# A change to a kernel

A Trainium2 kernel in raw Bass. Each change is traced through the code before it is run; then its result is given, and at the end why.

## The inputs

From the reference program:

~~~python
kernel_name = 'mk_gnn_preln_d4_gnn_r16_a83d61'
~~~

The reference program's inputs, by name, type and shape:

~~~text
x: float32 [3125, 128]
src: int32 [50000]
dst: int32 [50000]
edge_weight: float32 [50000]
L0_gnn_W0: float32 [128, 64]
L0_gnn_b0: float32 [64]
L0_gnn_W1: float32 [128, 64]
L0_gnn_b1: float32 [64]
L0_gnn_fc0: float32 [64, 1]
L0_gnn_bf0: float32 [1]
L0_gnn_fc1: float32 [64, 1]
L0_gnn_bf1: float32 [1]
L1_gnn_W_lin: float32 [128, 128]
L1_gnn_b_lin: float32 [128]
L1_gnn_W_att: float32 [256, 4]
L1_gnn_b_att: float32 [4]
L2_gnn_Wq1: float32 [128, 512]
L2_gnn_bq1: float32 [512]
L2_gnn_Wk1: float32 [128, 512]
L2_gnn_bk1: float32 [512]
L2_gnn_Wv1: float32 [128, 512]
L2_gnn_bv1: float32 [512]
L2_gnn_Ws1: float32 [128, 512]
L2_gnn_bs1: float32 [512]
L2_gnn_Wq2: float32 [512, 256]
L2_gnn_bq2: float32 [256]
L2_gnn_Wk2: float32 [512, 256]
L2_gnn_bk2: float32 [256]
L2_gnn_Wv2: float32 [512, 256]
L2_gnn_bv2: float32 [256]
L2_gnn_Ws2: float32 [512, 128]
L2_gnn_bs2: float32 [128]
L3_gnn_ln_gamma: float32 [128]
L3_gnn_ln_beta: float32 [128]
L3_gnn_W: float32 [128, 256]
L3_gnn_b: float32 [128]
~~~

## The kernel

This version passes the check below. Parts that the changes do not touch are left out, as marked.

~~~python
import concourse.bass as bass
from concourse import mybir
from contextlib import ExitStack
class Steps:
    def __init__(self, eng, sem, i, per, first=0):
        self.eng, self.sem, self.start, self.per, self.n = eng, sem, i * per + first, per, 0
    def did(self, ins):
        self.n += 1
        ins.then_inc(self.sem, 1)
    def link(self, ins):
        self.did(ins)
        self.eng.wait_ge(self.sem, self.start + self.n)
    def end(self):
        assert self.n == self.per, (self.n, self.per)
def gnn_stack(nc, a, out):
    f32, bf16, i32 = mybir.dt.float32, mybir.dt.bfloat16, mybir.dt.int32
    ALU, ACT, AX = mybir.AluOpType, mybir.ActivationFunctionType, mybir.AxisListType.X
    ds = bass.ds
    x_in, src_in, dst_in, w_in = a["x"], a["src"], a["dst"], a["edge_weight"]
    P, F = 128, 128
    N, E = x_in.shape[0], src_in.shape[0]
    NB = -(-N // P)
# ... lines 23 to 25 left out
    J = 400
    EP = E // J
    HU = 8
# ... lines 29 to 34 left out
    TP = T + 1 + (P * J - E) // P
# ... lines 36 to 39 left out
    NG = J // HU
    NS = 5
    JQ = J // 4
    assert EP * J == E and CH * CB == NB and NG % NS == 0 and NG % 2 == 0 and G * U >= (E + NB * (P - 1)) // P
    ctx = ExitStack()
    with ctx:
        def sb(name, shape, dt=f32):
            return ctx.enter_context(nc.sbuf_tensor(name, shape, dt))
        def sem(name):
            return ctx.enter_context(nc.semaphore(name))
        def dram(name, shape, dt=f32):
            return nc.dram_tensor(name, shape, dt, kind="Internal").ap()
        RW = (3, 2)
        rec_dram = [dram("rec_by_src", [P * TP, RW[0]]), dram("rec_by_dst", [P * TP, RW[1]])]
        loT_dram = [dram("loT_src", [J, P], bf16), dram("loT_dst", [J, P], bf16)]
        relT_dram = [dram("relT_by_src", [T, P], bf16), dram("relT_by_dst", [T, P], bf16)]
        dloT_dram = dram("dloT_by_src", [T, P], bf16)
        pos_dram = dram("softmax_by_position", [T * P, 8])
        t_v0 = dram("t_v0", [NP, F])
        t_v1 = dram("t_v1", [NP, 65])
        t_xl = dram("t_xl", [NP, 140])
        t_h2 = dram("t_h2", [NP, F])
        t_k2 = dram("t_k2", [NP, 256])
        t_v2 = dram("t_v2", [NP, 256])
        t_h3 = dram("t_h3", [NP, F])
        rows_h2 = dram("rows_of_h2_by_position", [P, T * F])
        x = sb("x_nodes", [P, NB, F])
        acc = sb("acc", [P, NB, 512])
        big = sb("big", [P, NB, 512])
        h2T = sb("h2T", [P, NP])
        rec = [sb("rec_s", [P, T, RW[0]]), sb("rec_d", [P, T, RW[1]])]
        blk = [sb("block_of_tile_s", [P, T], i32), sb("block_of_tile_d", [P, T], i32)]
        alpha = sb("alpha", [P, T, 4])
        ident = sb("ident", [P, P])
        iota_f = sb("iota_f", [P, P])
        pidx = sb("pidx", [P, 1])
        WORK = 11264
        work = sb("work", [P, WORK])
        zero_s = sb("zero_s", [P, P], bf16)
        def view(base, at, shape, dt=f32):
            n = 1
            for s in shape:
                n *= s
            words = n if dt in (f32, i32) else n // 2
            v = base[:, at:at + words]
            if dt != f32:
                v = v.bitcast(dt)
            if len(shape) == 2:
                v = v.rearrange("p (a b) -> p a b", a=shape[0])
            if len(shape) == 3:
                v = v.rearrange("p (a b c) -> p a b c", a=shape[0], b=shape[1])
            return v
        def carve(at, shape, dt=f32):
            return view(work, at, shape, dt)
        accf = acc[:, :, :].rearrange("p a b -> p (a b)")
        bigf = big[:, :, :].rearrange("p a b -> p (a b)")
        ring = carve(0, [U, F])
        ring140 = carve(0, [U, 140])
        ring256 = carve(0, [U, 256])
        oh = carve(4480, [2 * HU, P])
        ohm = carve(6528, [2 * HU, P], bf16)
        ohTb = carve(7552, [2, HU * P], bf16)
        w3b = carve(8576, [T, 3], bf16)
        wrest = carve(9216, [T])
        zero_b = carve(9664, [512], bf16)
        l0_small = carve(9920, [6, 32])
        relB = carve(10240, [2, HU * P], bf16)
        ohT = carve(8192, [2, HU * P])
        ohTq = carve(4480, [2, HU * P], bf16)
        ohw = carve(4480, [4, 512])
        prod = carve(5504, [4, 512])
        ohv = carve(8192, [2 * HU, P])
        mixed = carve(10240, [4, P])
        ohTr = carve(0, [2, HU * P], bf16)
        ohTd = carve(2048, [2, HU * P], bf16)
        dloB = carve(4096, [2, HU * P], bf16)
        ohhi1 = carve(5120, [2, HU * 26])
        pick1 = carve(5568, [HU * 104])
        looked = sb("looked", [P, 2, HU * 4])
        relw = sb("relw", [P, 2, HU, 5])
        base_hi = carve(3200, [2, HU * 25], bf16)
        base_lo = carve(3456, [2, HU * 25], bf16)
# ... lines 122 to 128 stand in the diff
        kI, oI = bigf[:, 0:J].bitcast(i32), bigf[:, J:2 * J].bitcast(i32)
        wF = bigf[:, 2 * J:3 * J]
        tI = bigf[:, 3 * J:4 * J].bitcast(i32)
        loF = [bigf[:, (4 + o) * J:(5 + o) * J] for o in (0, 1)]
        hiF = [bigf[:, (6 + o) * J:(7 + o) * J] for o in (0, 1)]
        rowI = [bigf[:, (8 + o) * J:(9 + o) * J].bitcast(i32) for o in (0, 1)]
        recE = [bigf[:, (10 + 3 * o) * J:(10 + 3 * o + RW[o]) * J].rearrange("p (j w) -> p j w", w=RW[o]) for o in (0, 1)]
        padb = bigf[:, 17 * J:18 * J]
        t0 = 18 * J
        iotaT = bigf[:, t0:t0 + T]
        flagT = bigf[:, t0 + T:t0 + 2 * T]
        mapI = [bigf[:, t0 + (2 + o) * T:t0 + (3 + o) * T].bitcast(i32) for o in (0, 1)]
        relF = bigf[:, t0 + 4 * T:t0 + 5 * T]
        dloF = bigf[:, t0 + 5 * T:t0 + 6 * T]
        dI = bigf[:, t0 + 6 * T:t0 + 7 * T].bitcast(i32)
        o1 = t0 + 7 * T
        relTs = view(bigf, o1, [4, P], bf16)
        dloTs = view(bigf, o1 + 256, [4, P], bf16)
        loTs = view(bigf, o1 + 1024, [4, P], bf16)
        o2 = o1 + 1280
        bval = bigf[:, o2:o2 + 26]
        til = bigf[:, o2 + 64:o2 + 64 + NB]
        tilI = bigf[:, o2 + 96:o2 + 96 + NB].bitcast(i32)
        end_ = bigf[:, o2 + 128:o2 + 128 + NB]
        jump = bigf[:, o2 + 160:o2 + 160 + NB]
        endc = bigf[:, o2 + 224:o2 + 225]
        posf = bigf[:, o2 + 256:o2 + 256 + NB]
        flag0 = bigf[:, o2 + 288:o2 + 289]
        lower = bigf[:, o2 + 320:o2 + 320 + P]
        ones = bigf[:, o2 + 448:o2 + 448 + P]
        assert o2 + 576 <= NB * 512
        pre = accf[:, 0:1 + NB * J]
        counts = pre[:, 1:1 + NB * J].rearrange("p (b t) -> p b t", t=J)
        before_tile = pre[:, 0:NB * J].rearrange("p (b t) -> p b t", t=J)
        f0 = 1 + NB * J + 3
        fill = [accf[:, f0:f0 + TP * RW[0]], accf[:, f0 + TP * RW[0]:f0 + TP * (RW[0] + RW[1])]]
        assert f0 + TP * 5 <= NB * 512
        sc_idx = sb("sc_idx", [P, NS * HU], i32)
        sc_rec = [sb("sc_rec_s", [P, NS * HU, RW[0]]), sb("sc_rec_d", [P, NS * HU, RW[1]])]
        idx_slot = sb("idx_slot", [P, U], i32)
        node_pos = sb("node_pos", [P, NB], i32)
        deg = [sb("degree_out", [P, NB]), sb("degree_in", [P, NB])]
        dhiF = h2T[:, 512:512 + T]
        XR = 4 * P
        keep = accf[:, 0:XR + 1]
        brk = accf[:, 514:514 + XR + 1]
        lead = accf[:, 1028:1028 + XR]
        notlead = accf[:, 1540:1540 + XR]
        trail = accf[:, 2052:2052 + XR]
        nottrail = accf[:, 2564:2564 + XR]
        tot = view(accf, 3076, [4, XR])
        pw = view(accf, 5124, [4, XR])
        run = view(accf, 7172, [4, XR])
        keyR = accf[:, 9220:9220 + XR]
        keyS = accf[:, 9732:9732 + T]
        rows = accf[:, 10148:10148 + 12 * (TQ + 1)].rearrange("p (n r) -> p n r", n=12)
        padk = accf[:, 11408:11408 + T]
        shown = carve(0, [XR, 8])
        hs = carve(0, [CB, F])
        xc = carve(640, [CB, F])
        sq = carve(1280, [CB, F])
        hT = carve(1920, [CN])
        vs = carve(2560, [CB, F])
        h_all, hn_all, msg_all = (accf[:, n * NP:(n + 1) * NP].rearrange("p (b f) -> p b f", f=F) for n in range(3))
        bst = view(accf, 3 * NP, [NB, 6])
        mean_var = view(accf, 3 * NP + 160, [NB, 2])
        dev, inv, shift = (accf[:, 3 * NP + 224 + 32 * n:3 * NP + 224 + 32 * n + NB] for n in range(3))
        st = sb("st", [P, 64])
        ps = ctx.enter_context(nc.psum_tensor("ps", [P, 8, 512], f32))
        psf = ps[:, :, :].rearrange("p a b -> p (a b)")
        psum_blocks = psf[:, 0:NP].rearrange("p (b f) -> p b f", f=P)
        node1 = sb("node1", [P, NB, 16])
        node12 = sb("node12", [P, NB, 3, 4], bf16)
        node11 = sb("node11", [P, NB, 3, 4], bf16)
        sums = sb("sums", [P, NB, 4])
        tmN = sb("tmN", [P, NB])
        rest = view(accf, 12000, [NB, 4])
        pE = sb("pE", [P, 2, HU, 4])
        zE = sb("zE", [P, 2, HU, 4])
        aS = sb("aS", [P, 2 * HU, 4])
# ... lines 209 to 281 left out
        def table_rows(t, i):
            return t[ds(i * CN, CN), :].rearrange("(b p) f -> p b f", p=P)
# ... lines 284 to 330 left out
        def loaded_blocks(engine, o, i, h):
            return [b for c in (0, QU) for b in nc.values_load_multi_w_load_instructions(
                blk[o][0:1, ds(i * U + h * HU + c, QU)], engines=[engine], min_val=0, max_val=NB - 1,
                skip_runtime_bounds_check_because="the sort counts block ends and takes the minimum with NB - 1")[1]]
        def tiles_of(i, h):
            return ds(i * U + h * HU, HU)
# ... lines 337 to 350 left out
        def bases_of(i, s):
            return before_tile[:, :, ds(i * 2 * HU + s * HU, HU)].rearrange("p b k -> p k b")
        @block.sync
        def _(sp):
            sp.wait_ge(s_pad, 1)
            sp.dma_start(kI[0:EP, :], src_in.rearrange("(p j) -> p j", j=J)).then_inc(s_key, 16)
            sp.dma_start(oI[0:EP, :], dst_in.rearrange("(p j) -> p j", j=J)).then_inc(s_key, 16)
            sp.dma_start(wF[0:EP, :], w_in.rearrange("(p j) -> p j", j=J)).then_inc(s_key, 16)
# ... lines 359 to 363 left out
            def key_rows(o):
                sp.wait_ge(ph("keyT_written"), 16 * o + 16)
                with sp.Fori(0, NG // 2) as i:
                    for s in (0, 1):
                        sp.wait_ge(ph("key_rows_used"), o * NG + i * 2 + s + 1)
                        at = ds(i * 2 * HU + s * HU, HU)
# ... lines 370 to 456 left out
            def rows_out(i, h):
                sp.wait_ge(s_gath[h], gathered("L2A", i))
                sp.sem_inc(s_gate, 1)
                sp.dma_start(rows_h2[:, ds((i * U + h * HU) * F, HU * F)].rearrange("p (k f) -> p k f", f=F),
                             ring[:, h * HU:(h + 1) * HU, :]).then_inc(s_rows[h], 16)
            def rows_in(i, h):
                sp.wait_ge(ph("ring_free"), RING["L2C"] * G * S4 + half_no(i, h) + 1)
                sp.sem_inc(s_gate, 1)
                sp.dma_start(ring[:, h * HU:(h + 1) * HU, :],
                             rows_h2[:, ds((i * U + h * HU) * F, HU * F)].rearrange("p (k f) -> p k f", f=F)).then_inc(s_rows[h], 16)
# ... lines 467 to 500 left out
            def values_out(i, blocks):
                sp.wait_ge(ph("node_filled"), FILLED["late"] + i + 1)
                sp.sem_inc(s_gate, 1)
                sp.dma_start(t_v2[ds(i * 2 * P, blocks * P), :].rearrange("(b p) f -> p b f", p=P),
# ... lines 505 to 529 left out
        def _(pool):
            nc.gpsimd.memset(ident[:, :], 0.0).then_inc(s_cst, 1)
            nc.gpsimd.memset(lower, 1.0).then_inc(s_cst, 1)
            nc.gpsimd.iota(iota_f[:, :], [[1, P]], base=0, channel_multiplier=0, allow_small_or_imprecise_dtypes=True).then_inc(s_cst, 1)
# ... lines 534 to 536 left out
            nc.gpsimd.iota(padb, [[3, J]], base=T * P - EP, channel_multiplier=1, allow_small_or_imprecise_dtypes=True).then_inc(s_cst, 1)
# ... lines 538 to 546 left out
            def scatter(o):
                def slots(i, h, free):
# ... lines 549 to 555 left out
                    nc.gpsimd.tensor_copy(sc_idx[:, at], rowI[o][:, ds(j, HU)]).then_inc(s_cp, 1)
                    nc.gpsimd.tensor_copy(sc_rec[o][:, at, :], recE[o][:, ds(j, HU), :]).then_inc(s_cp, 1)
# ... lines 558 to 602 left out
                        gate(sig(name, "_product"), nth(name, i, h) - S4 + 3)
                    fetch(h, range(0, QU))
                    if nxt:
                        slots(*nxt, again)
                    fetch(h, range(QU, HU))
                slots(0, 0, r > 0)
                for h in range(S4):
                    half(0, h, (0, h + 1) if h < S4 - 1 else (1, 0), r > 0 or h == S4 - 1)
                with pool.Fori(1, G - 1) as i:
                    for h in range(S4):
                        half(i, h, (i, h + 1) if h < S4 - 1 else (i + 1, 0), True)
                for h in range(S4):
                    half(G - 1, h, (G - 1, h + 1) if h < S4 - 1 else None, True)
            gate(s_filled, 32)
            scatter(0)
            gate(s_rec, 16)
            gate(ph("node_rows"), ROWS["n0"] + 16 * CH)
            gate(ph("rows_ready"), 2 * NG)
            gathers("L0h1", 0, t_v0, 128, ring)
            gate(ph("v1_table"), 16)
            gathers("L0h2", 0, t_v1, 65, ring)
            scatter(1)
            gate(ph("pos_written"), 16)
            for b in range(NB):
                nc.gpsimd.indirect_dma_start(
                    node1[:, b, 4:12], None, pos_dram,
                    bass.IndirectOffsetOnAxis(ap=node_pos[:, b:b + 1], axis=0)).then_inc(s_sc[b // CB], 16)
            gate(ph("xl_table"), 16 + 16 * NS)
            gathers("L1C", 1, t_xl, 140, ring140)
            gate(ph("node_rows"), ROWS["n2"] + 16 * CH)
            gathers("L2A", 1, t_h2, F, ring)
            gate(ph("sm_back"), 4)
            nc.gpsimd.memset(accf[:, 0:HALF_ACC], 0.0).then_inc(ph("L2C_zeroed"), 1)
            def tile_weights(i, h):
                s = h % 2
                nc.gpsimd.tensor_copy(relw[:, s, :, 0:1], rec[1][:, tiles_of(i, h), 1:2]).then_inc(ph("L2C_weights"), 1)
                nc.gpsimd.tensor_copy(relw[:, s, :, 1:5], alpha[:, tiles_of(i, h), :]).then_inc(ph("L2C_weights"), 1)
            def last_head(i, h, nxt):
                s = h % 2
                m = half_no(i, h)
                gate(ph("L2C_weights"), m * 2 + 2)
                for k in range(HU):
                    if k == 4 and nxt:
                        gate(ph("L2C_product"), m * HU + 4)
                        tile_weights(*nxt)
                    if k in OTHERS:
                        gate(ph("L2C_product"), m * HU + k + 1)
                        nc.gpsimd.tensor_scalar(ohw[:, k % 4, 3 * P:4 * P], iota_f[:, :], relw[:, s, k, 0:1],
                                                relw[:, s, k, 4:5], ALU.is_equal, ALU.mult).then_inc(ph("L2C_helped"), 1)
            tile_weights(0, 0)
            with pool.Fori(0, G - 1) as i:
                for h in range(S4):
                    last_head(i, h, (i, h + 1) if h < S4 - 1 else (i + 1, 0))
            for h in range(S4):
                last_head(G - 1, h, (G - 1, h + 1) if h < S4 - 1 else None)
            gate(ph("node_rows"), ROWS["n2b"] + 16 * CH)
            gate(ph("stage_free"), FREE["n2b"])
            gathers("L2D", 1, t_k2, 256, ring256)
            gate(ph("scored"), SCORED["L2D"])
            gate(ph("v2_table"), 16 * G)
            gathers("L2F", 1, t_v2, 256, ring256)
            gate(ph("node_rows"), ROWS["n3"] + 16 * CH)
            gathers("L3", 1, t_h3, F, ring)
        @block.vector
        def _(dve):
            V = nc.vector
            flow = Steps(dve, ph("flow"), 0, 0)
            link = flow.link
            def bc(v, n):
                return v.unsqueeze(len(v.shape)).to_broadcast(list(v.shape) + [n])
            link(V.memset(kI, NP))
            link(V.memset(oI, NP))
            link(V.memset(wF, 0.0))
            link(V.memset(fill[0], 0.0))
            link(V.memset(fill[1], 0.0))
            V.memset(bv4[:, :, :], 0.0)
            V.memset(fill[0].rearrange("p (t w) -> p t w", w=RW[0])[:, :, 1], -1.0)
            V.memset(fill[1].rearrange("p (t w) -> p t w", w=RW[1])[:, :, 1], -1.0).then_inc(s_pad, 1)
            V.memset(x[:, NFULL, :], 0.0).then_inc(s_xz, 1)
            link(V.memset(zero_s[:, :], 0.0))
# ... lines 683 to 694 stand in the diff
                link(V.tensor_copy(recE[o][:, :, 0].bitcast(i32), other))
                if o == 0:
                    link(V.tensor_copy(recE[0][:, :, 2], wF))
            def high_one_hots(o, i, s):
                return V.tensor_tensor(ohhi[:, s, :].rearrange("p (k b) -> p k b", b=NB),
                                       bc(hiF[o][:, ds(i * 2 * HU + s * HU, HU)], NB),
                                       bval[:, 0:NB].unsqueeze(1).to_broadcast([P, HU, NB]), ALU.is_equal)
            def count_tiles(o):
# ... lines 703 to 710 stand in the diff
                dve.sem_inc(ph("sort_steps"), 1)
                dve.wait_ge(ph("prefix"), o + 1)
                link(V.tensor_scalar(tilI, ps[:, 7, 0:NB], float(P - 1), None, ALU.add))
                link(V.tensor_single_scalar(tilI, tilI, 7, ALU.arith_shift_right))
                link(V.tensor_copy(til, tilI))
                link(V.tensor_tensor_scan(end_, til, til, 0.0, ALU.add, ALU.max))
                link(V.tensor_tensor(posf, end_, til, ALU.subtract))
                link(V.scalar_tensor_tensor(posf, posf, float(P), ps[:, 6, 0:NB], ALU.mult, ALU.add))
                link(V.tensor_tensor(jump[:, 0:NB - 1], posf[:, 1:NB], posf[:, 0:NB - 1], ALU.subtract))
                link(V.tensor_tensor(jump[:, 0:NB - 1], jump[:, 0:NB - 1], deg[o][:, 0:NB - 1], ALU.subtract))
                dve.wait_ge(ph("counts_kept"), (o + 1) * NG + 2)
                link(V.tensor_tensor(counts[:, 0:NB - 1, J - 1], counts[:, 0:NB - 1, J - 1], jump[:, 0:NB - 1], ALU.add))
                link(V.tensor_copy(pre[:, 0:1], posf[:, 0:1]))
                link(V.tensor_tensor(counts[:, 0, 0:1], counts[:, 0, 0:1], posf[:, 0:1], ALU.add))
                link(V.tensor_tensor_scan(pre[:, 1:1 + NB * J], pre[:, 1:1 + NB * J], pre[:, 1:1 + NB * J], 0.0, ALU.add, ALU.max))
                dve.sem_inc(ph("sort_steps"), 1)
                if o == 0:
                    link(V.tensor_scalar(node_pos[:, :], posf, float(T * P - 1), None, ALU.min))
                link(V.tensor_tensor(til, end_, ident[:, 0:NB], ALU.mult))
                link(V.tensor_reduce(endc, til, AX, ALU.add))
                link(V.tensor_scalar(flagT, iotaT, endc[:, 0:1], None, ALU.is_ge))
                dve.sem_inc(ph("sort_steps"), 1)
            def rows_of_edges(o):
                def low(i, s):
                    g = o * NG + i * 2 + s
                    dve.wait_ge(s_rowsB[s], (o * (NG // 2) + i + 1) * 16)
                    dve.wait_ge(ph("found"), g + 1)
                    V.tensor_scalar(ohTl[:, s, :], loB[:, s, :], pidx[:, 0:1], None, ALU.is_equal).then_inc(ph("key_rows_used"), 1)
                def high(i, s):
                    g = o * NG + i * 2 + s
                    dve.wait_ge(ph("base_high"), g + 1)
                    high_one_hots(o, i, s)
                    V.tensor_tensor(base_lo[:, s, :].rearrange("p (k b) -> p k b", b=NB), bases_of(i, s),
                                    base_hi[:, s, :].rearrange("p (k b) -> p k b", b=NB), ALU.subtract).then_inc(ph("base_low"), 1)
                def mask(i, s):
                    g = o * NG + i * 2 + s
                    dve.wait_ge(ph("compared"), g + 1)
                    V.tensor_tensor(earlier[:, s, :].rearrange("p (k e) -> p k e", e=P), psf[:, s * 1024:s * 1024 + HU * P].rearrange("p (k e) -> p k e", e=P),
                                    lower.unsqueeze(1).to_broadcast([P, HU, P]), ALU.mult).then_inc(ph("masked"), 1)
                def then(i, s):
                    g = o * NG + i * 2 + s
                    pos, posI = small[:, s, 8:16], small[:, s, 16:24].bitcast(i32)
                    low_, high_ = small[:, s, 24:32].bitcast(i32), small[:, s, 32:40].bitcast(i32)
                    v = lk[:, s, :].rearrange("p (k b) -> p k b", b=NB)
                    dve.wait_ge(ph("found"), g + 3)
                    place = Steps(dve, ph("place"), 0, 0)
                    place.start = g * 5
                    place.link(V.tensor_tensor(v, ps[:, 4 + s, 0:HU * NB].rearrange("p (k b) -> p k b", b=NB),
                                               ohhi[:, s, :].rearrange("p (k b) -> p k b", b=NB), ALU.mult))
                    dve.sem_inc(ph("found_used"), 1)
                    place.link(V.tensor_reduce(pos, v, AX, ALU.add))
                    place.link(V.tensor_tensor(posI, pos, padb[:, ds(i * 2 * HU + s * HU, HU)], ALU.add))
                    V.tensor_single_scalar(low_, posI, P - 1, ALU.bitwise_and)
                    V.tensor_single_scalar(high_, posI, 7, ALU.arith_shift_right).then_inc(ph("place"), 2)
                    dve.wait_ge(ph("place"), place.start + 5)
                    V.scalar_tensor_tensor(rowI[o][:, ds(i * 2 * HU + s * HU, HU)], low_, float(TP), high_, ALU.mult, ALU.add).then_inc(ph("rows_ready"), 1)
                last = NG // 2 - 1
                for s in (0, 1):
                    low(0, s)
                    high(0, s)
                mask(0, 0)
                with dve.Fori(0, last) as i:
                    mask(i, 1)
                    low(i + 1, 0)
                    then(i, 0)
                    high(i + 1, 0)
                    mask(i + 1, 0)
                    low(i + 1, 1)
                    then(i, 1)
                    high(i + 1, 1)
                mask(last, 1)
                then(last, 0)
                then(last, 1)
                dve.wait_ge(ph("map_ready"), o + 1)
                link(V.tensor_scalar(mapI[o], ps[:, 7, 0:T], float(NB - 1), None, ALU.min))
                dve.sem_inc(ph("map_kept"), 1)
            def layer_norm(s, xin, root_ready, to=hs):
                s.link(V.tensor_reduce(st[:, 0:CB], xin, AX, ALU.add))
                s.link(V.tensor_scalar(st[:, 8:8 + CB], st[:, 0:CB], 1.0 / F, None, ALU.mult))
                s.link(V.tensor_tensor(xc, xin, st[:, 8:8 + CB].unsqueeze(2).to_broadcast([P, CB, F]), ALU.subtract))
# ... lines 791 to 795 left out
                s.link(V.tensor_tensor(to, xc, st[:, 40:40 + CB].unsqueeze(2).to_broadcast([P, CB, F]), ALU.mult))
            def one_hots(out_t, o, i, h):
                return V.tensor_tensor(out_t, rec[o][:, tiles_of(i, h), 1:2].to_broadcast([P, HU, P]),
                                       iota_f[:, :].unsqueeze(1).to_broadcast([P, HU, P]), ALU.is_equal)
            def sweep_one_hots(name, o, weighted):
                def half(i, h):
# ... lines 802 to 804 left out
                    if weighted:
                        one_hots(ohm[:, at, :], o, i, h).then_inc(sig(name, "_plain"), 1)
                        dve.wait_ge(sig(name, "_plain"), nth(name, i, h) + 1)
                        w = rec[o][:, tiles_of(i, h), 2:3].to_broadcast([P, HU, P])
# ... lines 809 to 824 left out
            with dve.Fori(0, CH) as i:
                s = Steps(dve, ph("node_dve"), i, NLN, DONE["n0"])
                dve.wait_ge(ph("node_turned"), TURNED["n0"] + i + 1)
                layer_norm(s, x[:, ds(i * CB, CB), :], lambda: dve.wait_ge(ph("node_root"), ROOTS["n0"] + i + 1))
# ... lines 829 to 851 left out
            def encode(hop, agg, dg):
# ... lines 853 to 860 left out
                link(V.tensor_tensor(y, agg, bc(r, 64), ALU.mult))
                link(V.tensor_tensor(y, y, brow[:, 0:1, hop * 64:hop * 64 + 64].to_broadcast([P, NB, 64]), ALU.add))
                link(V.tensor_tensor(q, y, brow[:, 1:2, hop * 64:hop * 64 + 64].to_broadcast([P, NB, 64]), ALU.mult))
# ... lines 864 to 866 left out
                link(V.scalar_tensor_tensor(q, y, 0.0, bc(g, 64), ALU.min, ALU.mult))
# ... lines 868 to 888 left out
            with dve.Fori(0, CH) as i:
                s = Steps(dve, ph("node_dve"), i, N1, DONE["n1"])
                dve.wait_ge(ph("node_turned"), TURNED["n1"] + i + 1)
                layer_norm(s, x[:, ds(i * CB, CB), :], lambda: dve.wait_ge(ph("node_root"), ROOTS["n1"] + i + 1))
                s.link(V.tensor_scalar(hs, hs, 0.0, None, ALU.max))
                dve.wait_ge(ph("node_mm"), MM["n1"] + i + 1)
                s.link(V.tensor_tensor(xl[:, ds(i * CB, CB), :], psf[:, 1024:1024 + CN].rearrange("p (b f) -> p b f", f=F),
                                       rows3[:, 3:4, :].to_broadcast([P, CB, F]), ALU.add))
                dve.wait_ge(ph("n1_att"), i + 1)
                pa = psf[:, 3072:3072 + CB * 8].rearrange("p (b f) -> p b f", f=8)
                s.link(V.tensor_tensor(node1[:, ds(i * CB, CB), 0:4], pa[:, :, 0:4],
                                       battb[:, :].unsqueeze(1).to_broadcast([P, CB, 4]), ALU.add))
                s.link(V.tensor_copy(node1[:, ds(i * CB, CB), 12:16], pa[:, :, 4:8]))
# ... lines 902 to 912 left out
            def rel_one_hots(name, i, h, dst):
                dve.wait_ge(s_relB[h % 2], rel_count(name, i, h))
                return V.tensor_scalar(dst, relB[:, h % 2, :], pidx[:, 0:1], None, ALU.is_equal)
            def scores_first(i, h):
# ... lines 917 to 919 left out
                V.tensor_scalar(ohTd[:, s, :], dloB[:, s, :], pidx[:, 0:1], None, ALU.is_equal)
# ... lines 921 to 924 left out
                V.tensor_tensor(hi, bc(dhiF[:, tiles_of(i, h)], NB),
                                bval[:, 0:NB].unsqueeze(1).to_broadcast([P, HU, NB]), ALU.is_equal).then_inc(ph("L1_high"), 1)
            def scores_then(i, h):
# ... lines 928 to 933 left out
                V.tensor_tensor(two, ps[:, 2 * s:2 * s + 2, 0:416].rearrange("p c (z f) -> p c z f", f=4),
                                bc(hi, 4), ALU.mult).then_inc(ph("L1_picked"), 1)
# ... lines 936 to 941 left out
            def softmax(n, o, H, show):
# ... lines 943 to 951 left out
                link(V.tensor_tensor(keep[0:R, 1:XR], ky[:, 1:XR], ky[:, 0:XR - 1], ALU.is_equal))
                link(V.tensor_scalar(brk[0:R, :], keep[0:R, :], -1.0, BIG, ALU.add, ALU.mult))
                link(V.tensor_scalar(lead[0:R, :], ky, ky[:, 0:1], None, ALU.is_equal))
                link(V.tensor_scalar(notlead[0:R, :], lead[0:R, :], -1.0, BIG, ALU.add, ALU.mult))
                link(V.tensor_scalar(trail[0:R, :], ky, ky[:, XR - 1:XR], None, ALU.is_equal))
# ... lines 957 to 960 left out
                link(V.tensor_tensor(CONT[:, 1:R], KF[:, 1:R], KL[:, 0:R - 1], ALU.is_equal))
                link(V.tensor_tensor(ONE[:, 0:R], KF[:, 0:R], KL[:, 0:R], ALU.is_equal))
# ... lines 963 to 1031 left out
            def messages(i, h):
# ... lines 1033 to 1044 left out
                s.link(V.tensor_tensor(m, m, bc(z, 32), ALU.mult))
# ... lines 1046 to 1048 left out
            link(V.tensor_scalar(tmN[:, :], deg[1][:, :], 0.0, None, ALU.is_equal))
            link(V.tensor_tensor(xl, xl, bc(tmN[:, :], F), ALU.mult))
# ... lines 1051 to 1072 left out
            def keep_n2(i):
# ... lines 1074 to 1077 left out
                V.tensor_tensor(node1[:, i * CB:(i + 1) * CB, 0:4], ps[:, 7, 0:CB * 4].rearrange("p (b f) -> p b f", f=4),
                                qk_rows[:, :, F].unsqueeze(1).to_broadcast([P, CB, 4]), ALU.add).then_inc(ph("n2_evac"), 1)
# ... lines 1080 to 1086 left out
            def scores_l2a(i, h, nxt):
# ... lines 1088 to 1095 left out
                for k in range(HU):
                    dve.wait_ge(sig("L2A", "_q"), m * HU + k + 1)
                    q = ps[:, k % 4, :].rearrange("p (h c) -> p h c", h=4)
                    g = ring[:, h * HU + k, :].unsqueeze(1).to_broadcast([P, 4, F])
# ... lines 1100 to 1133 left out
            def first_head(i, h, k):
# ... lines 1135 to 1139 left out
                V.tensor_tensor(ohw[:, k % 4:k % 4 + 2, 0:P], ohm[:, s * HU + k:s * HU + k + 2, :],
                                relw[:, s, k:k + 2, 1:2].to_broadcast([P, 2, P]), ALU.mult).then_inc(ph("L2C_onehot"), 1)
            def values_l2c(i, h, nxt):
# ... lines 1143 to 1145 left out
                def add(k):
                    dve.wait_ge(ph("L2C_product"), m * HU + k + 1 + 4)
                    part = acc[:, ds(blocks[k], 1), :]
                    V.tensor_tensor(part, part, ps[:, k % 4, :].unsqueeze(1), ALU.add).then_inc(ph("L2C_added"), 1)
# ... lines 1150 to 1158 left out
            link(V.tensor_scalar(flags, bc(deg[1][:, :], 12), 0.0, None, ALU.is_gt))
# ... lines 1160 to 1185 left out
            def late_values(i, n):
# ... lines 1187 to 1190 left out
                V.tensor_tensor(s2[:, ds(i * 2 + n, 1), :], ps[:, 4 + n, 256:384].unsqueeze(1), bl2[:, 768:896].unsqueeze(1),
# ... lines 1192 to 1264 left out
            for i in range(CH):
                part = slice(i * CB, (i + 1) * CB)
                dve.wait_ge(ph("node_normed"), NORMED["n3b"] + (i + 1) * CB)
                link(V.tensor_tensor(hn_all[:, part, :], hn_all[:, part, :], rows3[:, 0:1, :].to_broadcast([P, CB, F]), ALU.mult))
                link(V.tensor_tensor(hn_all[:, part, :], hn_all[:, part, :], rows3[:, 1:2, :].to_broadcast([P, CB, F]), ALU.add))
                dve.sem_inc(ph("n3_rows"), 1)
                link(V.tensor_tensor(msg_all[:, part, :], hn_all[:, part, :], bc(sums[:, part, 2], F), ALU.mult))
                dve.sem_inc(ph("node_filled"), 1)
            link(V.tensor_tensor(x[:, :, :], x[:, :, :], rows3[:, 2:3, :].to_broadcast([P, NB, F]), ALU.add))
# ... lines 1274 to 1285 left out
            for i in range(CH):
                part = slice(i * CB, (i + 1) * CB)
                V.tensor_tensor(acc[:, part, 0:F], psum_blocks[:, part, :], bc(sums[:, part, 3], F), ALU.mult).then_inc(ph("node_dve"), 1)
# ... lines 1289 to 1294 left out
        def _(act):
            A = nc.scalar
            act.sem_inc(ph("counts_kept"), 2)
            def keep_counts(o):
                act.wait_ge(ph("keyT_turned"), o + 1)
                A.activation(loTs[0:JQ, :, :].rearrange("p q e -> p (q e)"), ps[0:JQ, 7, :], ACT.Copy).then_inc(ph("keyT_copied"), 1)
                with act.Fori(0, NG // 2) as i:
                    for s in (0, 1):
                        act.wait_ge(ph("counted"), o * NG + i * 2 + s + 3)
                        A.activation(counts[:, :, ds(i * 2 * HU + s * HU, HU)],
# ... lines 1305 to 1403 left out
                act.wait_ge(sig("L2A", "_scored"), m + 1)
                for k in range(HU):
                    act.wait_ge(sig("L2A", "_multiplied"), m * HU + k + 5)
                    for hd in (2, 3):
                        q = prod[:, k % 4, hd * P:(hd + 1) * P]
                        ins = A.activation(q, q, ACT.Copy, accum_out=aS[:, s * HU + k, hd:hd + 1])
                    ins.then_inc(ph("L2A_summed"), 1)
            act.sem_inc(sig("L2A", "_scored"), 2)
            each_half(act, sum_heads)
            softmax(1, 4, False)
            def weigh_heads(i, h):
                s = h % 2
                m = half_no(i, h)
                act.wait_ge(ph("L2C_weights"), m * 2 + 2)
                act.wait_ge(ph("L2C_plain"), m + 1)
                for k in range(HU):
                    act.wait_ge(ph("L2C_product"), m * HU + k + 1)
                    for hd in (0,) * (k >= HU - 2) + (1, 2) + (3,) * (k in BY_ACT):
                        ins = A.activation(ohw[:, k % 4, hd * P:(hd + 1) * P], ohm[:, s * HU + k, :], ACT.Copy,
                                           scale=relw[:, s, k, 1 + hd:2 + hd])
                    ins.then_inc(ph("L2C_scaled"), 1)
            each_half(act, weigh_heads)
            def keep_flags(i):
                act.wait_ge(ph("n2b_fl"), i + 1)
                A.activation(flT[0:12, i % 2, :], psf[0:12, 1024:1024 + CN], ACT.Copy).then_inc(ph("n2b_flT"), 1)
            act.wait_ge(ph("kept"), KEPT["L2C"])
            keep_flags(0)
            for i in range(CH):
                for h in range(4):
                    act.wait_ge(ph("n2b_o"), i * 4 + h + 1)
                    at = 2048 - 1024 * (h % 2)
                    A.activation(acc[:, i * CB:(i + 1) * CB, h * P:(h + 1) * P], psf[:, at:at + CN].rearrange("p (b f) -> p b f", f=P),
                                 ACT.Relu, bias=bs1T[:, h:h + 1]).then_inc(ph("n2b_h1"), 1)
                if i + 1 < CH:
                    keep_flags(i + 1)
            act.wait_ge(ph("stage_free"), FREE["n2b"])
            def late_in(i, n):
                act.wait_ge(ph("late_evac"), i * 2 + n + 1)
                A.activation(late_h[:, n, :].unsqueeze(1), acc[:, ds(i * 2 + n, 1), :], ACT.Copy).then_inc(ph("late_in"), 1)
            with act.Fori(0, G - 1) as i:
                for n in (0, 1):
                    late_in(i, n)
            late_in(G - 1, 0)
            softmax(2, 2, False, 0.5)
            act.wait_ge(ph("deg_ready"), 1)
            A.activation(sums[:, :, 1], sums[:, :, 3], ACT.Sqrt)
            A.activation(sums[:, :, 0], deg[1][:, :], ACT.Sqrt).then_inc(ph("deg_root"), 1)
            def scale_l2f(i, h):
                s = h % 2
                m = half_no(i, h)
                act.wait_ge(ph("L2F_weights"), m + 1)
                act.wait_ge(s_gath[h], gathered("L2F", i))
                for k in range(HU):
                    act.wait_ge(ph("L2F_taken"), m * HU + k + 1)
                    A.activation(mixed[:, k % 4, :], ring256[:, h * HU + k, 0:F], ACT.Copy,
                                 scale=relw[:, s, k, 1:2]).then_inc(ph("L2F_scaled"), 1)
            each_half(act, scale_l2f)
            root("n3")
            for i in range(CH):
                norm("n3", i, h_all, ACT.Relu, x)
            root("n3b")
            for i in range(CH):
                norm("n3b", i, hn_all, ACT.Identity, h_all)
            for i in range(CH):
                act.wait_ge(ph("node_turned"), TURNED["n3"] + i + 2)
                A.activation(h2T[:, i * CN:(i + 1) * CN], psf[:, 0:CN], ACT.Copy).then_inc(ph("node_hT"), 1)
            for i in range(CH):
                act.wait_ge(ph("node_turned"), TURNED["n4"] + i + 2)
                A.activation(h2T[:, i * CN:(i + 1) * CN], psf[:, 2048 * (i % 2):2048 * (i % 2) + CN], ACT.Copy).then_inc(ph("node_hT"), 1)
        @block.tensor
        def _(pe):
            M = nc.tensor
            def count(o):
                pe.wait_ge(ph("sort_steps"), SORTED["keys_ready"] + o * 4)
                for q in range(4):
                    last = M.transpose(ps[0:JQ, 7, q * P:(q + 1) * P], loF[o][:, q * JQ:(q + 1) * JQ], ident[:, :])
                last.then_inc(ph("keyT_turned"), 1)
                M.matmul(ps[:, 1, 0:NB], zero_s[:, :], zero_s[:, 0:NB], start=True, stop=False)
                with pe.Fori(0, NG // 2) as i:
                    for s in (0, 1):
# ... lines 1484 to 1491 stand in the diff
                pe.wait_ge(ph("sort_steps"), SORTED["degrees"] + o * 4)
                pe.wait_ge(ph("keyT_copied"), o + 1)
                M.matmul(ps[:, 6, 0:NB], lower, deg[o][:, :], start=True, stop=True)
                M.matmul(ps[:, 7, 0:NB], ones, deg[o][:, :], start=True, stop=True).then_inc(ph("prefix"), 1)
            def find(o):
                def compare(i, s):
                    g = o * NG + i * 2 + s
                    pe.wait_ge(ph("key_rows_used"), g + 3)
                    pe.wait_ge(ph("masked"), g + 1)
                    for k in range(HU):
                        at = s * 1024 + k * P
                        tile = ohTl[:, s, k * P:(k + 1) * P]
                        last = M.matmul(psf[:, at:at + P], tile, tile, start=True, stop=True)
                    last.then_inc(ph("compared"), 1)
                def add_up(i, s):
                    g = o * NG + i * 2 + s
                    pe.wait_ge(ph("masked"), g + 3)
                    pe.wait_ge(ph("base_low"), g + 1)
                    pe.wait_ge(ph("found_used"), g + 1)
                    for k in range(HU):
                        to = ps[:, 4 + s, k * NB:(k + 1) * NB]
                        tile, part = slice(k * P, (k + 1) * P), slice(k * NB, (k + 1) * NB)
                        M.matmul(to, ohTl[:, s, tile], base_hi[:, s, part], start=True, stop=False)
                        M.matmul(to, ohTl[:, s, tile], base_lo[:, s, part], start=False, stop=False)
                        last = M.matmul(to, earlier[:, s, tile], ohhi[:, s, part], start=False, stop=True)
                    last.then_inc(ph("found"), 1)
                end = NG // 2 - 1
                compare(0, 0)
                compare(0, 1)
                add_up(0, 0)
                with pe.Fori(0, end) as i:
                    add_up(i, 1)
                    compare(i + 1, 0)
                    add_up(i + 1, 0)
                    compare(i + 1, 1)
                add_up(end, 1)
                pe.wait_ge(ph("sort_steps"), SORTED["ends"] + o * 4)
                M.matmul(ps[:, 7, 0:T], ones[0:NB, :], flagT[0:NB, :], start=True, stop=True).then_inc(ph("map_ready"), 1)
            def open_sums(banks, first):
                for bank in range(banks):
                    w = P if bank >= 6 else 512
                    last = M.matmul(ps[:, bank, 0:w], zero_b[:, 0:P], zero_b[:, 0:w], start=first, stop=not first)
                return last
            def sweep_sums(name, o, width, degrees=False):
                product = sig(name, "_product")
                credit(pe, name, "_product", 2)
                banks = 8 if degrees else 7
                open_sums(banks, True)
                def half(i, h):
                    blocks = loaded_blocks(mybir.EngineType.PE, o, i, h)
                    pe.wait_ge(sig(name, "_onehot"), nth(name, i, h) + 1)
                    pe.wait_ge(s_gath[h], gathered(name, i))
                    for k in range(HU):
                        b = blocks[k]
                        s = (h % 2) * HU + k
                        if degrees:
                            M.matmul(ps[:, 7, ds(b * 3, 3)], ohm[:, s, :], w3b[:, ds(i * U + h * HU + k, 1), :], start=False, stop=False)
                        ins = M.matmul(psum_blocks[:, ds(b, 1), 0:width], oh[:, s, :], ring[:, h * HU + k, 0:width].unsqueeze(1),
                                       start=False, stop=False)
                    ins.then_inc(product, 1)
                    if name in RING:
                        pe.wait_ge(product, nth(name, i, h) + 3)
                        pe.sem_inc(ph("ring_free"), 1)
                each_half(pe, half)
                open_sums(banks, False).then_inc(ph("closed"), 1)
            pe.wait_ge(s_cst, 10)
            pe.sem_inc(ph("counted"), 2)
            pe.sem_inc(ph("found_used"), 2)
            pe.sem_inc(ph("found"), 2)
            pe.sem_inc(ph("masked"), 2)
            count(0)
            find(0)
            pe.wait_ge(s_w0, 128)
            pe.sem_inc(ph("n0_evac"), 1)
            with pe.Fori(0, CH) as i:
                pe.wait_ge(ph("node_dve"), DONE["n0"] + i * NLN + NLN)
                for b in range(CB):
                    last = M.transpose(psf[:, b * P:(b + 1) * P], hs[:, b, :], ident[:, :])
                last.then_inc(ph("node_turned"), 1)
                pe.wait_ge(ph("node_hT"), HT["n0"] + i + 1)
# ... lines 1572 to 1620 left out
            for h in range(4):
                at = ps[:, 5, h * 129:(h + 1) * 129] if h < 3 else ps[:, 6, 129:258]
                last = M.matmul(at, bq1T[:, h:h + 1].to_broadcast([P, P]), wkT[:, h, :], start=True, stop=True)
# ... lines 1624 to 1637 left out
            def score(i, h):
# ... lines 1639 to 1643 left out
                for k in range(HU):
# ... lines 1645 to 1648 left out
                    for c in range(3):
                        last = M.matmul(ps[:, bank, at + 100:at + 104].rearrange("p (b c f) -> p b c f", b=1, c=1), ohTr[:, s, k * P:(k + 1) * P],
                                        node11[:, ds(blocks[k], 1), c:c + 1, :], start=c == 0, stop=c == 2)
# ... lines 1652 to 1654 left out
            def softmax(n, H, show):
# ... lines 1656 to 1664 left out
                M.transpose(ps[0:H, 5, 0:TQ], keyR[0:TQ, 0:1].to_broadcast([TQ, H]), ident[0:TQ, 0:TQ])
                M.transpose(ps[0:H, 5, P:P + TQ], keyR[0:TQ, XR - 1:XR].to_broadcast([TQ, H]), ident[0:TQ, 0:TQ]).then_inc(ph("sm_ends_turned"), 1)
# ... lines 1667 to 1680 left out
            def look_up(name, i, h, blocks, one_hots):
# ... lines 1682 to 1684 left out
                for k in range(HU):
                    last = M.matmul(ps[:, 7, k * 12:(k + 1) * 12].unsqueeze(1), one_hots[:, h % 2, k * P:(k + 1) * P],
                                    table[:, ds(blocks[k], 1), :], start=True, stop=True)
# ... lines 1688 to 1700 left out
            def sums_c(i, h):
# ... lines 1702 to 1705 left out
                for k in range(HU):
                    last = M.matmul(psum_blocks[:, ds(blocks[k], 1), :], oh[:, (h % 2) * HU + k, :],
                                    ring140[:, h * HU + k, 0:F].unsqueeze(1), start=False, stop=False)
# ... lines 1709 to 1738 left out
            def queries_l2a(i, h):
# ... lines 1740 to 1743 left out
                for k in range(HU):
                    pe.wait_ge(sig("L2A", "_multiplied"), m * HU + k + 1)
                    M.matmul(ps[:, k % 4, :].unsqueeze(1), ohT[:, s, k * P:(k + 1) * P], big[:, ds(blocks[k], 1), :],
# ... lines 1747 to 1808 left out
            def queries_l2d(i, h):
# ... lines 1810 to 1813 left out
                for k in range(HU):
                    pe.wait_ge(sig("L2D", "_reduced"), m * HU + k + 1)
                    last = M.matmul(ps[:, k % 4, 0:256].unsqueeze(1), ohT[:, s, k * P:(k + 1) * P], q2[:, ds(blocks[k], 1), :],
# ... lines 1817 to 1836 left out
            def sums_f(i, h):
# ... lines 1838 to 1840 left out
                for k in range(HU):
                    pe.wait_ge(ph("L2F_mixed"), m * HU + k + 1)
                    M.matmul(psum_blocks[:, ds(blocks[k], 1), :], ohv[:, (h % 2) * HU + k, :], mixed[:, k % 4, :].unsqueeze(1),
# ... lines 1844 to 1894 left out
~~~

## The check

Each version is built for the chip and then run in the instruction-level simulator with its race detector on. The run must end, and the outputs must be finite and agree with the reference within bounds. A version can fail by a data race, a semaphore race, a deadlock, NaN or inf, wrong values, a read of memory that it has not written, or a refusal by the build. The simulator fills memory that was never written with NaN and refuses most reads of bytes that still belong to an earlier tile.

## Change 1, to the kernel above

~~~diff
--- before.py
+++ after.py
@@ -122,7 +122,9 @@
         loB = carve(5248, [2, HU * P], bf16)
         ohTl = carve(6272, [2, HU * P], bf16)
         earlier = carve(7296, [2, HU * P], bf16)
-        ohlo = carve(8320, [2 * HU, P], bf16)
+        ohlo = carve(8320, [2, P, HU], bf16)
+        iota_k = carve(0, [P, HU], bf16)
+        loK = carve(512, [J], bf16)
         ohhi = carve(9344, [2, HU * 25], bf16)
         lk = carve(9568, [2, HU * 25])
         small = carve(10096, [2, 64])
@@ -683,12 +685,14 @@
             dve.wait_ge(s_cst, 10)
             link(V.tensor_scalar(flag0, pidx[:, 0:1], float(EP), None, ALU.is_ge))
             link(V.tensor_scalar(padb, padb, flag0[:, 0:1], None, ALU.mult))
+            link(V.tensor_copy(iota_k, bc(iota_f[:, :], HU)))
             dve.sem_inc(ph("key_rows_used"), 2)
             def keys(o):
                 key, other = (kI, oI) if o == 0 else (oI, kI)
                 link(V.tensor_single_scalar(tI, key, P - 1, ALU.bitwise_and))
                 link(V.tensor_copy(loF[o], tI))
                 dve.sem_inc(ph("sort_steps"), 1)
+                link(V.tensor_copy(loK, loF[o]))
                 link(V.tensor_single_scalar(tI, key, 7, ALU.arith_shift_right))
                 link(V.tensor_copy(hiF[o], tI))
                 link(V.tensor_copy(recE[o][:, :, 1], loF[o]))
@@ -703,8 +707,8 @@
                 with dve.Fori(0, NG // 2) as i:
                     for s in (0, 1):
                         dve.wait_ge(ph("counted"), o * NG + i * 2 + s + 1)
-                        V.tensor_tensor(ohlo[:, s * HU:(s + 1) * HU, :], bc(loF[o][:, ds(i * 2 * HU + s * HU, HU)], P),
-                                        iota_f[:, :].unsqueeze(1).to_broadcast([P, HU, P]), ALU.is_equal)
+                        V.tensor_tensor(ohlo[:, s, :, :], loK[:, ds(i * 2 * HU + s * HU, HU)].unsqueeze(1).to_broadcast([P, P, HU]),
+                                        iota_k, ALU.is_equal)
                         high_one_hots(o, i, s).then_inc(ph("tile_keys"), 1)
                 dve.wait_ge(ph("degrees_summed"), o + 1)
                 link(V.tensor_copy(deg[o][:, :], ps[:, 1, 0:NB]))
@@ -1484,8 +1488,8 @@
                         pe.wait_ge(ph("tile_keys"), o * NG + i * 2 + s + 1)
                         pe.wait_ge(ph("counts_kept"), o * NG + i * 2 + s + 1)
                         for k in range(HU):
-                            M.matmul(ps[:, 1, 0:NB], ohlo[:, s * HU + k, :], ohhi[:, s, k * NB:(k + 1) * NB], start=False, stop=False)
-                            last = M.matmul(ps[:, 4 + s, k * NB:(k + 1) * NB], ohlo[:, s * HU + k, :],
+                            M.matmul(ps[:, 1, 0:NB], ohlo[:, s, :, k], ohhi[:, s, k * NB:(k + 1) * NB], start=False, stop=False)
+                            last = M.matmul(ps[:, 4 + s, k * NB:(k + 1) * NB], ohlo[:, s, :, k],
                                             ohhi[:, s, k * NB:(k + 1) * NB], start=True, stop=True)
                         last.then_inc(ph("counted"), 1)
                 M.matmul(ps[:, 1, 0:NB], zero_s[:, :], zero_s[:, 0:NB], start=False, stop=True).then_inc(ph("degrees_summed"), 1)
~~~

### Trace

1. The hunks in order.
 - Hunk 1: `ohlo` becomes `[2, P, HU]` bf16 at word 8320 of `work`. New are `iota_k` = `carve(0, [P, HU], bf16)` and `loK` = `carve(512, [J], bf16)`.
 - Hunk 2: DVE fills `iota_k` once before `keys`. Inside `keys(o)` it fills `loK` from `loF[o]`.
 - Hunk 3: the low one-hot compare now reads `loK` and `iota_k` and writes `ohlo[:, s, :, :]`.
 - Hunk 4: PE takes its stationary operand as `ohlo[:, s, :, k]`, into PSUM bank 1 and banks 4 and 5.

2. Sizes.
 - `ohlo`: 2·128·8 bf16 elements are 1024 words, 8320 to 9343. `ohhi` starts at 9344, so the extent is unchanged and fits.
 - `iota_k`: 128·8/2 = 512 words, 0 to 511.
 - `loK`: 400/2 = 200 words, 512 to 711.
 - `base_hi` begins at 3200 and `loB` at 5248, so the scratch of the sort itself is clear of both. No new SBUF is allocated.

3. Shapes and values of the compare.
 - `carve` with a two-entry shape gives `[128, 128, 8]`, and `bc(iota_f[:, :], HU)` is also `[128, 128, 8]`, holding e at `[p, e, k]`.
 - `loK[:, ds(...,8)].unsqueeze(1).to_broadcast([P, P, HU])` is `[128, 128, 8]`, holding key k of the group. The result at `[p, e, k]` is key k == e, the old array with its last two dims swapped.
 - Values 0 to 127 are exact in bf16. The innermost run has unit step, and all tensors are SBUF tensors starting at partition 0. The operands are legal.

4. The matmul operand. `ohlo[:, s, :, k]` has 128 partitions and 128 columns stepping 8 elements. Dim 0 is still the partition, the later dim an element step inside the row. Both matmuls of each k use the same slice, so bank 1 and bank `4 + s` still receive lowᵀ·high. Start and stop flags are unchanged. Legal, and right as long as `ohlo` is right.

5. Ordering of the new DVE writes in the first sort.
 - `link(V.tensor_copy(iota_k, ...))` waits for its own completion. It comes after `dve.wait_ge(s_cst, 10)`.
 - `link(V.tensor_copy(loK, loF[o]))` follows the linked copy into `loF[o]`. The extra `flow` counts come from the running `self.n`, so no printed constant goes stale.
 - For o = 0, trip i = 0, s = 0: DVE waits `counted` >= 1, met by PE's `sem_inc(ph("counted"), 2)`. `loK[0:8]` and `iota_k` are valid. Trip i = 25 reads `loK[400-8·50+400...]`, which is a miscount: NG = 400/8 = 50, NG // 2 = 25, so i ends at 24.

6. With that correction, the middle trip i = 12, s = 0 reads `loK[192:200]`. The last, i = 24, s = 1, reads 24·16 + 8 = 392 to 399. Within bounds. Reuse of `ohlo` half s is still held by `counted`: trip g waits g + 1, which with the two credits means group g − 2 is done. The first sort is sound.

7. Question: does `iota_k` live until the second sort? It is written once, before `keys` is defined, and nothing in the diff writes it again. `count_tiles(1)` reads all 512 words. Other names on these words are `ring = carve(0, [U, F])`, `hs = carve(0, [CB, F])`, `xc = carve(640, [CB, F])`, `ohTr` and `shown`.

8. `ring` first. Pool runs `gate(ph("rows_ready"), 2 * NG)` before `gathers("L0h1", 0, t_v0, 128, ring)`. `rows_ready` gains one per group per sort, so 100 means both sorts are complete. The gathers cannot hit the tables early.

9. `hs` next. PE's printed order is `count(0)`, `find(0)`, `pe.wait_ge(s_w0, 128)`, then the n0 loop with `pe.wait_ge(ph("node_dve"), DONE["n0"] + i * NLN + NLN)` and transposes of `hs[:, b, :]`. No `count(1)` stands before that loop, so PE's second count can only come after it.
 - DVE's n0 loop calls `layer_norm(s, x[...], ...)` with the default `to=hs`, whose last printed link is `V.tensor_tensor(to, xc, ...)`. NLN increments per trip include that write, so PE passes n0 only after DVE wrote `hs` CH times.
 - Could DVE do all of `count_tiles(1)` before n0? Its wait at o = 1 is `counted` >= 50 + 2i + s + 1. After `count(0)` the value is 2 + 50 = 52, so groups 0 and 1 pass. Group 2 needs 53, which only `count(1)` on PE provides. So DVE must have run n0 before group 2, whatever the left-out call order is. Groups 2 to 49 of the second sort come after the `hs` writes.

10. Bytes hit. Taking CB = 5, as `carve(640, ...)` right after `hs` implies for 128-word rows, `hs` covers words 0 to 639: all of `iota_k` and words 512 to 639 of `loK`. `xc` from 640 covers the rest of `loK`. `loK` may be refreshed by `keys(1)`; where that call stands is left out. `iota_k` is not refreshed on any printed line.

11. Consequence. `iota_k` then holds fp32 layer-norm values read as pairs of bf16. Equality with an integer key 0 to 127 at the right e is rare, so `ohlo` for sort 1 is nearly all zero. Bank 1 gives a wrong `deg[1]`, `counts` are wrong, and `pre` and `rowI[1]` put many edges at the same positions. Records by destination are lost, and the sums, softmax by destination and in-degree follow.

12. Failure kind. The overwrite is by DVE itself, and PE's n0 chain and `count(1)` separate it from the later reads, so it is ordered rather than racing. The words are written, so no never-written read. A NaN bit pattern compares unequal and yields 0, so `ohlo` stays 0 or 1. Positions only shrink, and `blk` is capped at NB − 1, so indices stay in range. No wait count changes, so no hang. Concurrent scatters to equal rows are a lesser possibility of a reported race.

13. Forecast: the layout swap itself is right and the first sort works. The second sort compares against a table that `hs` has overwritten on every schedule, giving finite but wrong outputs. Ranked below it are a reported collision of scatters and a NaN on the way.

Verdict before the run: it gives wrong values (chance of passing: 4 in 100).

### Result

The version produced NaN or inf.

~~~text
NonfiniteError: work has 124 nan elements, 0.0946044921875%
~~~

## Trying a fix

Steps 9 to 11 found the fault: `hs` overwrites `iota_k`. 124 is 0.0946044921875% of 131072, exactly P·P·HU, the size of that operand of `work`. Step 12 alone misses that reading such halves as bf16 yields NaN, which the simulator rejects. The tables need words that n0 leaves alone.

~~~diff
--- before.py
+++ after.py
@@ -124,6 +124,6 @@
         earlier = carve(7296, [2, HU * P], bf16)
         ohlo = carve(8320, [2, P, HU], bf16)
-        iota_k = carve(0, [P, HU], bf16)
-        loK = carve(512, [J], bf16)
+        iota_k = carve(3712, [P, HU], bf16)
+        loK = carve(4224, [J], bf16)
         ohhi = carve(9344, [2, HU * 25], bf16)
         lk = carve(9568, [2, HU * 25])
~~~

`iota_k` takes words 3712 to 4223 and `loK` 4224 to 4423. That is past `vs` (ends 3199) and `base_lo` (ends 3655), and before `oh` at 4480 and `loB` at 5248. `ring` covers part of it, but its gathers wait for `rows_ready` of both sorts. No count or allocation changes. The remaining risk is a left-out view or early user of these words; the printed layout makes that unlikely. Chance of passing: 88 in 100.

The patched version passed the check.

The run confirms that the layout swap holds in both sorts once its tables lie off the n0 scratch; no chip ran the patched version. The patch cures the fault, adds no wait and gives up no part of the change. The move of `loK` was not tested apart from that of `iota_k`. The open risk in left-out views did not show. "Step 12 alone misses" is false: step 13 too forecasts "finite but wrong outputs".

## Why change 1 failed

The rule comes from the code: a constant written once has to keep its words until its last read, here the compare of the second sort. The kernel before the change compared with `iota_f`, a tensor of its own, and `loF` in `big`, so the n0 views in `work` (`hs`, `xc` and the others) cover neither.

A chip would be harmed too (not run): the overwritten table spoils the second sort whatever a NaN does.

The trace in hindsight. Steps 7 to 11 reach the real cause, though step 7's list of names is not exact: `xc` starts at word 640, past `iota_k`, and `ring140` and `ring256`, which also start at word 0, are missing. Their gathers come after the first ones into `ring` on Pool, so the conclusion stands. Step 12 names the wrong kind: "A NaN bit pattern compares unequal and yields 0, so `ohlo` stays 0 or 1." It looked only at the result of the compare and assumed that a NaN in an operand goes unreported.

Step 11 had already set down "fp32 layer-norm values read as pairs of bf16". The low half of an fp32 word is nearly arbitrary, and about one bf16 pattern in 256 is NaN. Over 128 · 512 low halves that gives about 254, or 127 if half the words are zero, as after a ReLU; n0's own lines are partly left out, so the exact count is not derived. Either way NaN is likely to be met in the operand before any wrong output exists. Step 13 ranked that outcome last.

Step 5's trip i = 25 with `loK[400-8·50+400...]` was wrong; step 5 itself called it a miscount, and step 6 gave the right range. Step 13's possible scatter collision was reported by no run; the patched version keeps the table intact, so its supposed source is gone.

To carry over. When a constant table is moved into shared scratch, list every name on those words between its one write and its last read, the phases between two calls of a routine included. If fp32 bytes may then be read as bf16, count the NaN patterns, since the check also reports NaN met on the way.
